# A change to a kernel

A Trainium2 kernel in raw Bass. Each change is traced through the code before it is run; then its result is given, and at the end why.

## The inputs

From the reference program:

~~~python
kernel_name = 'mk_seq_preln_d2_jaxref_r8_7c849b'
~~~

The reference program's inputs, by name, type and shape:

~~~text
L0_attn_x: float32 [2, 1024, 512]
L0_attn_Wq: float32 [512, 512]
L0_attn_Wk: float32 [512, 128]
L0_attn_Wv: float32 [512, 128]
L0_attn_Wo: float32 [512, 512]
L0_ffn_kernel: float32 [512, 512]
L0_ffn_bias: float32 [512]
L1_attn_qkv_w: float32 [12288, 512]
L1_attn_out_w: float32 [512, 4096]
L1_attn_gate_w: float32 [4096, 512]
L1_attn_norm_w: float32 [4096]
L1_ffn_W: float32 [512, 512]
L1_ffn_b: float32 [512]
L1_ffn_A: float32 [64, 512]
L1_ffn_B: float32 [512, 64]
L1_ffn_gate_w: float32 [4, 512]
L1_ffn_gate_b: float32 [4]
~~~

## The kernel

This version passes the check below. Parts that the changes do not touch are left out, as marked.

~~~python
from contextlib import ExitStack
import concourse.bass as bass
from concourse import mybir
F32 = mybir.dt.float32
F32R = mybir.dt.float32r
BF16 = mybir.dt.bfloat16
F16 = mybir.dt.float16
ALU = mybir.AluOpType
ACT = mybir.ActivationFunctionType
AX_X = mybir.AxisListType.X
P = 128
BATCH, SEQ, DIM = 2, 1024, 512
TILES = BATCH * SEQ // P
SEQ_TILES = SEQ // P
KC = DIM // P
HEADS, KV_HEADS, HEAD_DIM = 32, 8, 16
REP = HEADS // KV_HEADS
EPS = 1e-5
# ... lines 19 to 26 left out
class Core:
    def __init__(self, nc, ctx):
        self.nc, self.ctx, self.owned = nc, ctx, []
    def sb(self, name, shape, dt=F32):
        return self.ctx.enter_context(self.nc.sbuf_tensor(name, shape, dt))
    def banks(self):
        whole = self.ctx.enter_context(self.nc.psum_tensor("bank", [P, 8, 512], F32))
        return [whole[:, n, :] for n in range(8)], [whole[:, n:n + 2, :] for n in range(0, 8, 2)]
    def sem(self, name):
        self.owned.append(self.ctx.enter_context(self.nc.semaphore(name)))
        return self.owned[-1]
# ... lines 38 to 42 left out
            def _(pool):
                for sem in sems:
                    pool.sem_inc(sem, 1)
# ... lines 46 to 48 left out
            def _(pool):
                for sem in self.owned:
                    pool.sem_clear(sem)
# ... lines 52 to 55 left out
def layernorm_scales(core, tag, stats, mu, rstd, stats_ready, tiles=slice(0, TILES)):
    nc = core.nc
    tmp = core.sb(f"ln_tmp_{tag}", [P, 4, tiles.stop - tiles.start])
    step = core.sem(f"ln_step_{tag}")
    root = core.sem(f"ln_root_{tag}")
    me, mo = stats[:, tiles, 1], stats[:, tiles, 4]
    ve, vo = stats[:, tiles, 2], stats[:, tiles, 5]
    a, b, var, r = (tmp[:, n, :] for n in range(4))
    def vector(dve):
        n = [0]
        def chain(ins):
            n[0] += 1
            ins.then_inc(step, 1)
            dve.wait_ge(step, n[0])
        stats_ready(dve)
        chain(dve.tensor_tensor(mu[:, tiles], me, mo, ALU.add))
        chain(dve.tensor_scalar(mu[:, tiles], mu[:, tiles], 0.5, None, ALU.mult))
        chain(dve.tensor_tensor(a, me, mo, ALU.subtract))
        chain(dve.tensor_scalar(a, a, 0.5, None, ALU.mult))
        chain(dve.tensor_tensor(a, a, a, ALU.mult))
        chain(dve.tensor_tensor(b, ve, vo, ALU.add))
        chain(dve.tensor_scalar(b, b, 1.0 / DIM, EPS, ALU.mult, ALU.add))
        chain(dve.tensor_tensor(var, a, b, ALU.add))
        dve.wait_ge(root, 1)
        chain(dve.reciprocal(r, a))
        chain(dve.tensor_tensor(b, r, r, ALU.mult))
        chain(dve.tensor_tensor(b, b, var, ALU.mult))
        chain(dve.tensor_scalar(b, b, -0.5, 1.5, ALU.mult, ALU.add))
        chain(dve.tensor_tensor(rstd[:, tiles], r, b, ALU.mult))
    def scalar(act):
# ... lines 86 to 91 stand in the diff
        for c in range(KC):
            core.nc.scalar.copy(hi[:, c, :], raw[:, c, :]).then_inc(ready[0], 1)
    def vector(eng):
        for c in range(KC):
            eng.wait_ge(ready[0], c + 1)
            eng.tensor_tensor(lo[:, c, :], raw[:, c, :], hi[:, c, :], ALU.subtract).then_inc(ready[1], 1)
    return scalar, vector
QKV_TILES = ("v", "qA0", "qB0", "qA1", "qB1", "kAB", "kBA")
BLOCK = 512
BLOCKS = BATCH * SEQ // BLOCK
BLOCK_TILES = BLOCK // P
PARTS = 3
HALF_DIM = HEAD_DIM // 2
Q_ITEMS = 4
ITEMS = Q_ITEMS + 1
STORES = PARTS * ITEMS
V_COLS = HEAD_DIM + 1
# ... lines 109 to 115 stand in the diff
        NP_ = 5
# ... lines 117 to 136 stand in the diff
        w_in = core.sems("qkv_w_in", NT)
        tables_in = core.sems("qkv_tables_in", SEQ // BLOCK)
        sign_in = core.sem("qkv_sign_in")
        w_kept = core.sem("qkv_w_kept")
        w_split = core.sem("qkv_w_split")
        stats_done = core.sem("qkv_stats_done")
        normed = core.sem("qkv_normed")
# ... lines 144 to 146 left out
        projected = core.sem("qkv_projected")
        multiplied = core.sem("qkv_multiplied")
        rotated = core.sem("qkv_rotated")
        staged_h = core.sem("qkv_staged_h")
# ... lines 151 to 167 stand in the diff
        def rotated_tile(item):
            m = item % ITEMS
            return products[m // 2][:, m % 2, :]
        values_T = products[2][:, 3, :]
        def stage(item, part):
            n, m = divmod(item, ITEMS)
            return staged[:, n % 2, m, part, :]
        def stored_before(eng, item):
            n = item // ITEMS
            if n >= 2:
                eng.wait_ge(stored[n % 2], 16 * STORES * (n // 2))
        with nc.Block() as block:
            @block.sync
            def _(sp):
                xv = x_dram.rearrange("b (t p) d -> p (b t) d", p=P)
                def load_x(n):
                    sp.dma_start(X[:, BLOCK_TILES * n:BLOCK_TILES * (n + 1), :],
                                 xv[:, BLOCK_TILES * n:BLOCK_TILES * (n + 1), :]).then_inc(x_in[n], 16)
                def load_tables(h):
# ... lines 187 to 192 stand in the diff
                        load_tables(0)
                        sp.dma_start(sign[:, :], sign_dram).then_inc(sign_in, 16)
                load_x(1)
# ... lines 196 to 215 stand in the diff
                        sp.wait_ge(stored[0], 16 * STORES * 2)
                        for g in range(KEPT):
                            load_group(sp, g)
# ... lines 219 to 224 stand in the diff
                                            w_hi[:, k, :, :].rearrange("p c n -> p (c n)"), ALU.subtract
                                            ).then_inc(w_split, 1)
                for n in range(BLOCKS):
                    for i in range(PAIRS):
                        t = products[i]
                        pool.wait_ge(multiplied, multiplies(n, 2 * i + 2))
                        if i < 2:
                            nc.gpsimd.tensor_tensor(t[:, 0, :], t[:, 0, :], t[:, 2, :], ALU.subtract
                                                    ).then_inc(rotated, 1)
                            nc.gpsimd.tensor_tensor(t[:, 1, :], t[:, 1, :], t[:, 3, :], ALU.add).then_inc(rotated, 1)
                        else:
                            nc.gpsimd.tensor_tensor(t[:, 0, :], t[:, 0, :], t[:, 1, :], ALU.add).then_inc(rotated, 1)
                        for item in items(n, i):
                            pool.wait_ge(staged_h, item + 1)
                            nc.gpsimd.tensor_tensor(rotated_tile(item), rotated_tile(item), stage(item, 0), ALU.subtract
                                                    ).then_inc(rest, 1)
            @block.scalar
            def _(act):
# ... lines 243 to 252 left out
                def high(item):
                    act.wait_ge(rotated, item + 1)
# ... lines 255 to 257 left out
                    nc.scalar.copy(stage(item, 0), rotated_tile(item)).then_inc(staged_h, 1)
                def middle(item):
                    act.wait_ge(rest, item + 1)
                    nc.scalar.copy(stage(item, 1), rotated_tile(item)).then_inc(staged_m, 1)
# ... lines 262 to 267 left out
                def lay_v(n):
                    b, c = divmod(n, SEQ // BLOCK)
                    act.wait_ge(v_turned, n + 1)
                    act.wait_ge(v_set, 1)
                    size = KV_HEADS * SEQ_TILES * V_COLS
                    to = V[:, b * size:(b + 1) * size].rearrange("p (h t d) -> p t h d", t=SEQ_TILES, d=V_COLS)
                    nc.scalar.copy(to[:, BLOCK_TILES * c:BLOCK_TILES * (c + 1), :, 0:HEAD_DIM],
# ... lines 275 to 285 stand in the diff
                normalize(1)
                for s in range(BLOCK_TILES):
                    keep_w(s + 1)
                    high_x(s)
                    if s + 2 < BLOCK_TILES:
                        normalize(s + 2)
                for k in range(BLOCK_TILES + 1, NT):
                    keep_w(k)
                scales[1][1](act)
                for n in range(BLOCKS):
                    more = n + 1 < BLOCKS
                    x = BLOCK_TILES * (n + 1)
                    first = ITEMS * n
# ... lines 299 to 324 left out
                    if n + 2 < BLOCKS:
                        scales[n + 2][1](act)
                high(ITEMS * BLOCKS - 1)
                middle(ITEMS * BLOCKS - 1)
            @block.vector
            def _(dve):
                def count(t):
# ... lines 332 to 341 stand in the diff
                    dve.tensor_tensor(xT_lo[:, n % 2, :, s * P:(s + 1) * P],
                                      ps_x[t % 2][:, :].rearrange("p (c n) -> p c n", n=P),
                                      xT_hi[:, n % 2, :, s * P:(s + 1) * P], ALU.subtract).then_inc(lo_done, 1)
                def multiply(n, k):
                    pair = (k - 1) // 2
                    half = n % (SEQ // BLOCK)
                    t = products[pair]
                    cols = slice(BLOCK * half, BLOCK * (half + 1))
# ... lines 350 to 353 left out
                    src = ps_p[(NT * n + k) % NP_][:, :]
# ... lines 355 to 360 left out
                    for to, table in by:
                        dve.tensor_tensor(t[:, to, :], src, tables[:, table, cols], ALU.mult).then_inc(multiplied, 1)
                def low(item):
                    dve.wait_ge(staged_m, item + 1)
                    dve.tensor_tensor(stage(item, 2), rotated_tile(item), stage(item, 1), ALU.subtract
                                      ).then_inc(staged_l, 1)
                for t in range(BLOCK_TILES):
                    count(t)
                scale(0)
                for t in range(BLOCK_TILES):
                    low_x(t)
# ... lines 372 to 377 stand in the diff
                        if n and k == 3:
                            low(ITEMS * n - 1)
                        multiply(n, k)
                        if k <= BLOCK_TILES:
                            if n + 1 < BLOCKS:
                                low_x(x + k - 1)
                            if n + 2 < BLOCKS:
# ... lines 385 to 394 left out
            def _(pe):
                def transpose_x(t):
                    pe.wait_ge(normed, t + 1)
                    if t >= 2:
                        pe.wait_ge(lo_done, t - 1)
                    for c in range(KC):
                        mm = pe.transpose(ps_x[t % 2][:, c * P:(c + 1) * P], xn[:, t % 2, c * P:(c + 1) * P],
                                          ident_f[:, :])
                    mm.then_inc(transposed, 1)
                def turn_v(n):
                    pe.wait_ge(v_kept, n + 1)
                    if n:
                        pe.wait_ge(v_out, n)
# ... lines 408 to 413 stand in the diff
                    for k in range(NT):
                        i = NT * n + k
                        if k == 0:
                            pe.wait_ge(hi_done, BLOCK_TILES * (n + 1))
                            pe.wait_ge(lo_done, BLOCK_TILES * (n + 1))
# ... lines 419 to 421 left out
                        if j >= 0:
                            if j % NT == 0:
                                pe.wait_ge(v_kept, j // NT + 1)
                            else:
                                pe.wait_ge(multiplied, multiplies(*divmod(j, NT)))
# ... lines 427 to 438 left out
def load_heads(sp, g, QT, KT, Q_dram, K_dram, q_in, k_in):
    slot, at = g % KEPT, 0
    for part, count in ((0, 3), (1, 2), (2, 1)):
        rows = slice(HEAD_DIM * at, HEAD_DIM * (at + count))
        key = K_dram[g, HEAD_DIM * part:HEAD_DIM * (part + 1), :]
        sp.dma_start(KT[rows, slot, :], key.unsqueeze(0).broadcast_to([count, HEAD_DIM, SEQ])).then_inc(k_in[slot], 16)
# ... lines 445 to 451 stand in the diff
        OH = P // HEAD_DIM
        HALF = SEQ_TILES // 2
        WIDE = P // REP
        UNITS = [
# ... lines 456 to 461 left out
        SLOTS = [(0, (0, 1, 2, 3), P), (1, (0, 1, 2, 3), 2 * P), (2, (0, 1), 512), (2, (2, 3), 512),
# ... lines 463 to 479 left out
        ORDER, at = [], 0
# ... lines 481 to 511 left out
        ps_s = pairs[0:2]
        ps_t = [pairs[2][:, 0, :], pairs[2][:, 1, :]]
        ps_oT = [pairs[3][:, 0, :], pairs[3][:, 1, :]]
        room = KC * DIM // (SEQ_TILES * P)
        w_raw = [O[:, room * n:room * (n + 1), :, :].rearrange("p a t n -> p (a t n)").rearrange(
            "p (c n) -> p c n", n=DIM) for n in range(len(prefetch))]
# ... lines 518 to 524 stand in the diff
        max_step = core.sem("att_max_step")
        t_ready = core.sem("att_t_ready")
        e_ready = core.sem("att_e_ready")
        pv_done = core.sem("att_pv_done")
        kept = core.sem("att_kept")
# ... lines 530 to 535 left out
        def columns(slot, q, n, step):
            flat = slot.rearrange("p b n -> p (b n)")
            return flat[:, 0:n * step].rearrange("p (h k) -> p h k", k=step)[:, :, 0:(q + 1) * P]
        with nc.Block() as block:
            @block.sync
            def _(sp):
# ... lines 542 to 547 stand in the diff
                    sp.wait_ge(s_read, IN_S[("turn_max", g)] + 1)
                    sp.dma_start(QT[STACK:ROWS, g % KEPT, :, :].rearrange("m h (q n) -> m h q n", n=P),
                                 mx_T[:, g % 2, :]).then_inc(max_in[g % KEPT], 16)
                    if g >= 1 and g + KEPT - 1 < GROUPS:
                        sp.wait_ge(t_ready, REP * NU * g)
                        load_group(sp, g + KEPT - 1)
                for slot in range(KEPT):
                    uses = len(range(slot, GROUPS, KEPT))
                    for one, each in ((q_in[slot], 48), (k_in[slot], 48), (max_in[slot], 16)):
                        sp.wait_ge(one, each * uses)
            @block.gpsimd
            def _(pool):
                for n, (_, w_hi, w_lo) in enumerate(prefetch):
                    for c in range(KC):
                        pool.wait_ge(w_split, KC * n + c + 1)
                        nc.gpsimd.tensor_tensor(w_lo[:, c, :], w_raw[n][:, c, :], w_hi[:, c, :], ALU.subtract
                                                ).then_inc(w_rest, 1)
                zero = pool.to_reg(0.0)
                for U in range(ALL):
                    pool.wait_ge(e_ready, REP * U + REP)
                    a = 0
                    for key, q, count in UNITS[U % NU]:
                        if key == q:
                            e = E[:, U % RING, :, a:a + P]
                            nc.gpsimd.affine_select(e, e, [[0, REP], [1, P]], ALU.is_ge, zero, base=0,
                                                    channel_multiplier=-1).then_inc(causal, 1)
                        a += count * P
            @block.scalar
            def _(act):
                for n, (_, w_hi, _) in enumerate(prefetch):
# ... lines 578 to 583 stand in the diff
                        i = REP * U + j
                        act.wait_ge(t_ready, i + 1)
                        if j == 0 and U >= RING:
                            act.wait_ge(pv_done, U - RING + 1)
                        nc.scalar.activation(E[:, U % RING, j, :], ps_t[i % 2], ACT.Exp, scale=SCALE
                                             ).then_inc(e_ready, 1)
                    if event[0] == "keep":
                        _, g, half = event
                        act.wait_ge(pv_done, NU * g + HALF_DONE[half] + 1)
                        if g >= 2:
                            act.wait_ge(s_ready, IN_S[("back", g - 2)] + 1)
                        nc.scalar.copy(oT[:, g % 2, half, :], ps_oT[half]).then_inc(kept, 1)
            @block.vector
            def _(dve):
                def max_parts(g, step):
                    slot, base = g % 2, STEPS * g
                    m, rest, part = mx[:, slot, :, :], mx_rest[:, slot, :, :], mx_part[:, slot, :, :, :]
                    if step == 0:
# ... lines 602 to 604 left out
                        dve.tensor_copy(part[:, 0, :, :], m).then_inc(max_step, 1)
                    else:
                        dve.wait_ge(max_step, base + step)
                        if step == 2:
                            dve.tensor_copy(part[:, 1, :, :], rest).then_inc(max_step, 1)
# ... lines 610 to 616 stand in the diff
                    n = IN_S[event]
                    slot = ps_s[n % 2]
                    dve.wait_ge(s_ready, n + 1)
                    if event[0] == "max":
                        _, g, k = event
                        q, heads, step = SLOTS[k]
# ... lines 623 to 634 left out
                    if event[0] == "back":
                        g = event[1]
                        acc = slot.rearrange("p b n -> p (b n)").rearrange("p (q h c) -> p q h c", h=REP, c=WIDE)
                        if g == 0:
                            dve.wait_ge(w_rest, KC * len(prefetch))
                        if g >= 1:
                            dve.wait_ge(s_read, IN_S[("back", g - 1)] + 1)
                        dve.reciprocal(o_den[:, :, :], acc[:, :, :, HEAD_DIM]).then_inc(den_ready, 1)
                        dve.wait_ge(den_ready, g + 1)
                        first = REP * g % OH * HEAD_DIM
                        to = O[:, REP * g // OH, :, first:first + REP * HEAD_DIM]
                        dve.tensor_tensor(to.rearrange("p q (h d) -> p q h d", d=HEAD_DIM), acc[:, :, :, 0:HEAD_DIM],
                                          o_den[:, :, :].unsqueeze(3).broadcast_to([P, SEQ_TILES, REP, HEAD_DIM]),
                                          ALU.mult).then_inc(s_read, 1)
            @block.tensor
            def _(pe):
                def scores_for_max(slot, g, k):
                    q, heads, step = SLOTS[k]
                    flat = slot.rearrange("p b n -> p (b n)")
                    for h, j in enumerate(heads):
                        for a in range(0, (q + 1) * P, 512):
                            b = min(a + 512, (q + 1) * P)
                            to, diagonal = h * step, b == (q + 1) * P
# ... lines 658 to 677 left out
                def times_v(U):
# ... lines 679 to 682 left out
                    for key, q, count in UNITS[u]:
# ... lines 684 to 687 left out
                        first = (SEQ_TILES * g + key) * V_COLS
                        for j in range(REP):
                            mm = pe.matmul(ps_oT[half][WIDE * j:WIDE * (j + 1), c:c + b - a], V[:, first:first + WIDE],
                                           E[:, U % RING, j, a:b], start=(key == 0), stop=(u == HALF_DONE[half]),
# ... lines 692 to 698 stand in the diff
                        slot = ps_s[n % 2]
                        if n >= 2:
                            pe.wait_ge(s_read, n - 1)
                    if event[0] == "max":
                        _, g, k = event
                        if k == 0:
                            pe.wait_ge(k_in[g % KEPT], 48 * (g // KEPT + 1))
                            pe.wait_ge(q_in[g % KEPT], 48 * (g // KEPT + 1))
                        scores_for_max(slot, g, k)
                    if event[0] == "turn_max":
                        g = event[1]
                        pe.wait_ge(max_step, STEPS * (g + 1))
                        pe.transpose(max_rows(slot), mx_part[:, g % 2, :, :, :].rearrange("p m h q -> p (m h q)"),
                                     ident_b[:, :]).then_inc(s_ready, 1)
# ... lines 713 to 724 left out
def project_tiles(nc, banks, tag, X, w_hi, w_lo, ident_f, stats_out, source=None, stats_in=None, bias=None):
    with ExitStack() as ctx:
        core = Core(nc, ctx)
# ... lines 728 to 730 left out
        normed = core.sem(f"{tag}_normed")
# ... lines 732 to 739 left out
        if ln:
            mu = core.sb(f"{tag}_mu", [P, TILES])
            rstd = core.sb(f"{tag}_rstd", [P, TILES])
            xn = core.sb(f"{tag}_xn", [P, 2, DIM])
# ... lines 744 to 748 left out
        with nc.Block() as block:
            @block.sync
            def _(sp):
                if bias is not None:
                    sp.dma_start(bias_all[:, :], bias.unsqueeze(0).broadcast_to([P, DIM])).then_inc(bias_in, 16)
                    sp.wait_ge(bias_in, 16)
            @block.gpsimd
            def _(pool):
                if bias is not None:
                    pool.wait_ge(bias_in, 16)
                    for t in range(TILES):
                        pool.wait_ge(added, t + 1)
                        nc.gpsimd.tensor_tensor(X[:, t, :], X[:, t, :], bias_all[:, :], ALU.add).then_inc(biased, 1)
            @block.scalar
            def _(act):
                if ln:
                    ln_scalar(act)
                for t in range(TILES):
                    act.wait_ge(transposed, t + 1)
                    if t >= 2:
                        act.wait_ge(projected, t - 1)
                    nc.scalar.copy(xT_hi[:, t % 2, :], ps_xT[t % 2][:, :]).then_inc(hi_done, 1)
            @block.vector
            def _(dve):
                if ln:
                    ln_vector(dve)
                def normalize(t):
                    if t >= 2:
                        dve.wait_ge(transposed, t - 1)
                    dve.tensor_scalar(xn[:, t % 2, :], X[:, t, :], mu[:, t:t + 1], rstd[:, t:t + 1],
                                      ALU.subtract, ALU.mult).then_inc(normed, 1)
                def count(t):
                    dve.wait_ge(biased if bias is not None else added, t + 1)
                    dve.bn_stats(stats_out[:, t, :], X[:, t, :]).then_inc(counted, 1)
                for s in range(-2, TILES + 2):
                    if ln and s + 2 < TILES:
                        normalize(s + 2)
                    if 0 <= s + 1 < TILES:
# ... lines 787 to 790 left out
                        dve.tensor_tensor(xT_lo[:, t % 2, :], ps_xT[t % 2][:, :], xT_hi[:, t % 2, :],
                                          ALU.subtract).then_inc(lo_done, 1)
                    if 0 <= s - 1 < TILES:
                        t = s - 1
                        dve.wait_ge(projected, t + 1)
                        if ln:
                            dve.wait_ge(normed, t + 1)
                        dve.tensor_tensor(X[:, t, :], X[:, t, :], ps_y[t % 2][:, :], ALU.add).then_inc(added, 1)
# ... lines 799 to 801 left out
            def _(pe):
                def transpose_x(t):
                    if ln:
                        pe.wait_ge(normed, t + 1)
                    if t >= 2:
                        pe.wait_ge(lo_done, t - 1)
                    for c in range(KC):
                        mm = pe.transpose(ps_xT[t % 2][:, c * P:(c + 1) * P], source(t)[:, c, :], ident_f[:, :])
                    mm.then_inc(transposed, 1)
                transpose_x(0)
                transpose_x(1)
                for t in range(TILES):
                    pe.wait_ge(lo_done, t + 1)
                    if t >= 2:
                        pe.wait_ge(added, t - 1)
                    n = 0
                    for x, w in passes((xT_hi, xT_lo), (w_hi, w_lo)):
                        for c in range(KC):
                            mm = pe.matmul(ps_y[t % 2][:, :], x[:, t % 2, c * P:(c + 1) * P], w[:, c, :],
                                           start=(n == 0), stop=(n == 3 * KC - 1))
                            n += 1
                    mm.then_inc(projected, 1)
                    if t + 2 < TILES:
                        transpose_x(t + 2)
def normalize_transposed(core, ps_xT, b, X, mu, rstd, xn, xT_hi, xT_lo, stats, ident_f, lo_done):
    tag = f"l1n{b}"
    nc = core.nc
    normed = core.sem(f"{tag}_normed")
# ... lines 830 to 832 left out
    def scalar(act):
        ln_scalar(act)
        for t in range(SEQ_TILES):
            act.wait_ge(transposed, t + 1)
            nc.scalar.copy(xT_hi[:, :, t * P:(t + 1) * P],
                           ps_xT[t % 4][:, :].rearrange("p (c n) -> p c n", n=P)).then_inc(hi_done, 1)
    def vector(dve):
        ln_vector(dve)
        for s in range(SEQ_TILES + 1):
            if s < SEQ_TILES:
                t = SEQ_TILES * b + s
                if s >= 2:
                    dve.wait_ge(transposed, s - 1)
                dve.tensor_scalar(xn[:, s % 2, :], X[:, t, :], mu[:, t:t + 1], rstd[:, t:t + 1],
                                  ALU.subtract, ALU.mult).then_inc(normed, 1)
            if s >= 1:
                t = s - 1
                dve.wait_ge(hi_done, t + 1)
                dve.tensor_tensor(xT_lo[:, :, t * P:(t + 1) * P],
                                  ps_xT[t % 4][:, :].rearrange("p (c n) -> p c n", n=P),
                                  xT_hi[:, :, t * P:(t + 1) * P], ALU.subtract).then_inc(lo_done, 1)
# ... lines 854 to 863 left out
def linear_attend_buffers(core, kT, qd):
# ... lines 865 to 882 left out
    scales = core.sb("l1_scales", [P, L1_PAIR, 2])
# ... lines 884 to 888 left out
def linear_attend_semaphores(core):
# ... lines 890 to 910 left out
    root = core.sem("l1_root")
# ... lines 912 to 916 left out
def linear_attend(nc, banks, buffers, sems, b, X, mu, rstd, xT_hi, xT_lo, qkv_w, out_w, gate_w, norm_w, decay,
                  q_decay_dram, scales_dram, stats_in, stats_out, ident_f, next_loads):
    tag = f"l1a{b}"
    with ExitStack() as ctx:
        core = Core(nc, ctx)
        HP = L1_PAIR
# ... lines 923 to 926 left out
        CH = C // H
# ... lines 928 to 933 left out
        ORDER = ([("v", t) for t in range(3)] + [("fill", ROW_FILLS)] + [("v", t) for t in range(3, 6)]
# ... lines 935 to 944 left out
        NP_, NA, NY = L1_BANKS
        RMS_STEPS = 6
# ... lines 947 to 993 left out
        with nc.Block() as block:
            @block.sync
            def _(sp):
                def load_raw(turn, n):
                    kind, h = FILL_OF[n]
                    src = gate_w[turn, h] if kind == "g" else qkv_w[turn, h, "qkv".index(kind)]
# ... lines 1000 to 1067 left out
            def _(act):
# ... lines 1069 to 1082 left out
                with act.Fori(TURNS * b, TURNS * (b + 1)) as it:
                    owed = None
                    for event in ORDER:
                        kind = event[0]
                        if event in IN_P:
                            n = IN_P.index(event)
                            act.wait_ge(p_ready, p_count(it, n))
                            if kind == "v":
                                to, src, func = v[:, event[1], :], ps_p[n % NP_][:, 0:HP * P], ACT.Silu
# ... lines 1092 to 1125 left out
            def _(dve):
# ... lines 1127 to 1196 left out
                step = [RMS_STEPS * b]
# ... lines 1198 to 1201 left out
                var, r, t1 = rms[:, 0, :], rms[:, 2, :], rms[:, 3, :]
# ... lines 1203 to 1213 left out
            def _(pe):
# ... lines 1215 to 1222 left out
                with pe.Fori(TURNS * b, TURNS * (b + 1)) as it:
                    for event in ORDER:
# ... lines 1225 to 1281 left out
                        if kind == "out":
# ... lines 1283 to 1285 left out
                            for c in chunks:
                                pairs = [(v[:, c, h * P:(h + 1) * P], sc[:, chunk(c)])]
# ... lines 1288 to 1301 left out
def routed_ffn(nc, banks, X, w_raw, a_raw, lb_raw, raw_in, b_dram, gate_b_dram, out_dram, stats_in, ident_f):
    with ExitStack() as ctx:
        core = Core(nc, ctx)
# ... lines 1305 to 1311 left out
        bias = core.sb("ffn1_bias", [P, DIM])
        gate_b = core.sb("ffn1_gate_b", [P, NR])
        mu = core.sb("ffn1_mu", [P, TILES])
        rstd = core.sb("ffn1_rstd", [P, TILES])
        xn = core.sb("ffn1_xn", [P, 2, DIM])
# ... lines 1317 to 1335 left out
        normed = core.sem("ffn1_normed")
# ... lines 1337 to 1349 left out
        stored = core.sem("ffn1_stored")
        ROUTE = 11
        ln_vector, ln_scalar = layernorm_scales(core, "ffn1", stats_in, mu, rstd, lambda dve: None)
        with nc.Block() as block:
            @block.sync
            def _(sp):
                sp.dma_start(bias[:, :], b_dram.unsqueeze(0).broadcast_to([P, DIM])).then_inc(bias_in, 16)
                sp.dma_start(gate_b[:, :], gate_b_dram.unsqueeze(0).broadcast_to([P, NR])).then_inc(bias_in, 16)
                out_v = out_dram.rearrange("b (t p) d -> p (b t) d", p=P)
                for t in range(0, TILES, 2):
                    sp.wait_ge(finished, t + 2)
                    sp.dma_start(out_v[:, t:t + 2, :], X[:, t:t + 2, :]).then_inc(stored, 16)
                sp.wait_ge(stored, 16 * TILES // 2)
            @block.gpsimd
            def _(pool):
                pool.wait_ge(bias_in, 32)
                for t in range(TILES):
                    pool.wait_ge(normed, t + 1)
                    nc.gpsimd.tensor_tensor(X[:, t, :], X[:, t, :], bias[:, :], ALU.add).then_inc(biased, 1)
# ... lines 1369 to 1404 left out
            def _(dve):
# ... lines 1406 to 1411 left out
                step = [0]
# ... lines 1413 to 1471 left out
                for s in range(-1, TILES + 1):
                    t = s + 1
                    if t < TILES:
# ... lines 1475 to 1477 left out
                        dve.tensor_tensor(xT_lo[:, t % 2, :], ps_xT[t % 2][:, :], xT_hi[:, t % 2, :],
                                          ALU.subtract).then_inc(lo_done, 1)
# ... lines 1480 to 1488 left out
            def _(pe):
# ... lines 1490 to 1504 left out
                def transpose_x(t):
                    pe.wait_ge(normed, t + 1)
# ... lines 1507 to 1517 left out
                def turn_lora(t):
                    if t >= 0:
# ... lines 1520 to 1522 left out
                        pe.transpose(ps_lT[0:MAX_R, 0:P], lora[:, t % 2, :], ident_f[:, :]).then_inc(lora_turned, 1)
# ... lines 1524 to 1551 left out
def l1_constants():
# ... lines 1553 to 1562 left out
    scales = np.stack([k_decay.T, np.broadcast_to(np.exp(-slope * P), (P, L1_HEADS))], -1)
    pairs = L1_HEADS // 2
# ... lines 1565 to 1569 left out
def preln_layers(nc, ins, out):
    Q_dram = nc.dram_tensor("query_parts", (BATCH * HEADS, PARTS * HEAD_DIM, SEQ), BF16, kind="Internal").ap()
    K_dram = nc.dram_tensor("key_parts", (BATCH * KV_HEADS, PARTS * HEAD_DIM, SEQ), BF16, kind="Internal").ap()
    with ExitStack() as ctx:
        core = Core(nc, ctx)
        banks, pairs = core.banks()
        X = core.sb("X", [P, TILES, DIM])
        ident_f = core.sb("identity_f32", [P, P])
        ident_b = core.sb("identity_bf16", [P, P], BF16)
# ... lines 1579 to 1597 stand in the diff
            E = part.sb("att_exp", [P, 5, REP, 512])
            QT = part.sb("att_QT", [ROWS, KEPT, REP, SEQ], BF16)
            KT = part.sb("att_KT", [ROWS, KEPT, SEQ], BF16)
            stored = part.sems("parts_stored", 2)
            q_in = part.sems("att_q_in", KEPT)
# ... lines 1603 to 1615 stand in the diff
            project_tiles(nc, banks, "ffn0", X, *w_ffn0, ident_f, stats[1], stats_in=stats[0],
                          bias=ins["L0_ffn_bias"])
        kT = core.sb("l1_kT", [P, L1_PAIR, SEQ])
        qd = core.sb("l1_qd", [P, SEQ])
        w_raw = kT[:, :, :].rearrange("p h (o d) -> p (h o) d", d=DIM)
        a_raw = qd[0:RANKS[-1] + len(RANKS), 0:DIM]
# ... lines 1622 to 1626 left out
        with ExitStack() as layer1:
            part = Core(nc, layer1)
# ... lines 1629 to 1631 left out
            sems = linear_attend_semaphores(part)
            mu, rstd = (part.sb(f"l1_{name}", [P, TILES]) for name in ("mu", "rstd"))
            for b in range(BATCH):
                linear_attend(nc, banks, buffers, sems, b, X, mu, rstd, xT_hi, xT_lo, ins["L1_attn_qkv_w"],
# ... lines 1636 to 1648 left out
def l0_columns(wq, wk, wv):
# ... lines 1650 to 1653 left out
    tiles = [wv, q[:, 0, :, :, 0], q[:, 0, :, :, 1], q[:, 1, :, :, 0], q[:, 1, :, :, 1], k, k[:, :, ::-1, :]]
# ... lines 1655 to 1685 left out
~~~

## The check

Each version is built for the chip and then run in the instruction-level simulator with its race detector on. The run must end, and the outputs must be finite and agree with the reference within bounds. A version can fail by a data race, a semaphore race, a deadlock, NaN or inf, wrong values, a read of memory that it has not written, or a refusal by the build. The simulator fills memory that was never written with NaN and refuses most reads of bytes that still belong to an earlier tile.

## Change 1, to the kernel above

~~~diff
--- before.py
+++ after.py
@@ -86,6 +86,42 @@
         act.wait_ge(step, 8)
         nc.scalar.activation(a, var, ACT.Sqrt).then_inc(root, 1)
     return vector, scalar
+def row_scales(core, tag, stats, tiles):
+    nc = core.nc
+    n = tiles.stop - tiles.start
+    tmp = core.sb(f"rows_tmp_{tag}", [P, 8, n])
+    rstd = core.sb(f"rows_rstd_{tag}", [P, n])
+    offset = core.sb(f"rows_offset_{tag}", [P, n])
+    step = core.sem(f"rows_step_{tag}")
+    root = core.sem(f"rows_root_{tag}")
+    scaled = core.sem(f"rows_scaled_{tag}")
+    me, mo = stats[:, tiles, 1], stats[:, tiles, 4]
+    ve, vo = stats[:, tiles, 2], stats[:, tiles, 5]
+    d, both, v, e, var, std, r, t = (tmp[:, k, :] for k in range(8))
+    def vector(dve):
+        dve.tensor_tensor(d, me, mo, ALU.subtract).then_inc(step, 1)
+        dve.tensor_tensor(both, me, mo, ALU.add).then_inc(step, 1)
+        dve.tensor_tensor(v, ve, vo, ALU.add).then_inc(step, 1)
+        dve.wait_ge(step, 3)
+        dve.scalar_tensor_tensor(e, d, DIM / 4, d, ALU.mult, ALU.mult).then_inc(step, 1)
+        dve.wait_ge(step, 4)
+        dve.tensor_tensor(e, e, v, ALU.add).then_inc(step, 1)
+        dve.wait_ge(step, 5)
+        dve.tensor_scalar(var, e, 1.0 / DIM, EPS, ALU.mult, ALU.add).then_inc(step, 1)
+        dve.wait_ge(root, 1)
+        dve.reciprocal(r, std).then_inc(step, 1)
+        dve.wait_ge(step, 7)
+        dve.tensor_tensor(t, r, r, ALU.mult).then_inc(step, 1)
+        dve.wait_ge(step, 8)
+        dve.scalar_tensor_tensor(t, t, -0.5, var, ALU.mult, ALU.mult).then_inc(step, 1)
+        dve.wait_ge(step, 9)
+        dve.scalar_tensor_tensor(rstd[:, :], t, 1.5, r, ALU.add, ALU.mult).then_inc(step, 1)
+        dve.wait_ge(step, 10)
+        dve.scalar_tensor_tensor(offset[:, :], both, -0.5, rstd[:, :], ALU.mult, ALU.mult).then_inc(scaled, 1)
+    def scalar(act):
+        act.wait_ge(step, 6)
+        nc.scalar.activation(std, var, ACT.Sqrt).then_inc(root, 1)
+    return vector, scalar, scaled, rstd, offset
 def split_weight(core, tag, raw, hi, lo, loaded, count, ready):
     def scalar(eng):
         eng.wait_ge(loaded, count)
@@ -109,7 +145,24 @@
 KEPT = 3
 STACK = 6 * HEAD_DIM
 ROWS = STACK + MAX_PARTS
-def project_qkv(nc, banks, x_dram, w_dram, tables_dram, sign_dram, X, V, ident_f, Q_dram, K_dram, room, load_group, stored):
+def store_part(sp, item, part, staged, Q_dram, K_dram, stored):
+    n, m = divmod(item, ITEMS)
+    b, c = divmod(n, SEQ // BLOCK)
+    cols = slice(BLOCK * c, BLOCK * (c + 1))
+    at = HEAD_DIM * part
+    if m < Q_ITEMS:
+        first = HEADS * b + HEADS // 2 * (m // 2)
+        at += HALF_DIM * (m % 2)
+        to = Q_dram[first:first + HEADS // 2, at:at + HALF_DIM, cols]
+    else:
+        to = K_dram[KV_HEADS * b:KV_HEADS * (b + 1), at:at + HEAD_DIM, cols]
+    sp.dma_start(to, staged[:, n % 2, m, part, :]).then_inc(stored[n % 2], 16)
+def staged_tiles(room):
+    flat = room.rearrange("p s j n -> p (s j n)")
+    return flat[:, 0:ITEMS * PARTS * BLOCK].bitcast(BF16).rearrange("p (s m r n) -> p s m r n", s=2, m=ITEMS, r=PARTS)
+LATE_ITEMS = range(ITEMS * (BLOCKS - 1), ITEMS * BLOCKS)
+def project_qkv(nc, banks, x_dram, w_dram, tables_dram, sign_dram, constants, X, V, KT, ident_f, ident_b, mask_f, mask_s,
+                Q_dram, K_dram, room, load_group, stored):
     with ExitStack() as ctx:
         core = Core(nc, ctx)
         NT = len(QKV_TILES)
@@ -117,20 +170,17 @@
         PAIRS = 3
         flat = room.rearrange("p s j n -> p (s j n)")
         STAGED = ITEMS * PARTS * BLOCK
-        staged = flat[:, 0:STAGED].bitcast(BF16).rearrange("p (s m r n) -> p s m r n", s=2, m=ITEMS, r=PARTS)
+        staged = staged_tiles(room)
         W_RAW = flat[:, STAGED // 2:STAGED // 2 + NT * DIM].rearrange("p (k n) -> p k n", n=DIM)
         w_hi = core.sb("qkv_w_hi", [P, NT, KC, P], F32R)
         w_lo = core.sb("qkv_w_lo", [P, NT, KC, P], F32R)
         tables = core.sb("rope_tables", [P, 2, SEQ])
         stats = core.sb("qkv_stats", [P, TILES, 6])
-        mu = core.sb("qkv_mu", [P, TILES])
-        rstd = core.sb("qkv_rstd", [P, TILES])
         xn = core.sb("qkv_xn", [P, 2, DIM])
         xT_hi = core.sb("qkv_xT_hi", [P, 2, KC, BLOCK], F32R)
         xT_lo = core.sb("qkv_xT_lo", [P, 2, KC, BLOCK], F32R)
         products = [core.sb(f"rope_products{n}", [P, 4, BLOCK]) for n in range(2)]
         products.append(flat[:, STAGED:STAGED + 4 * BLOCK].rearrange("p (k n) -> p k n", n=BLOCK))
-        offset = core.sb("qkv_offset", [P, TILES])
         sign = core.sb("rope_sign", [P, 1])
         ps_x, ps_p, ps_v = banks[0:2], banks[2:2 + NP_], banks[7]
         x_in = core.sems("qkv_x_in", BLOCKS)
@@ -151,17 +201,17 @@
         rest = core.sem("qkv_rest")
         staged_m = core.sem("qkv_staged_m")
         staged_l = core.sem("qkv_staged_l")
-        offset_done = core.sem("qkv_offset_done")
         v_kept = core.sem("qkv_v_kept")
         v_turned = core.sem("qkv_v_turned")
         v_out = core.sem("qkv_v_out")
         v_set = core.sem("qkv_v_set")
+        constants_in = core.sem("qkv_constants_in")
+        constants_cast = core.sem("qkv_constants_cast")
         MULTIPLIES = 10
         def multiplies(n, k):
             return MULTIPLIES * n + (2 * k if k <= Q_ITEMS else 2 * Q_ITEMS + k - Q_ITEMS)
-        scales = [layernorm_scales(core, f"qkv{n}", stats, mu, rstd,
-                                   lambda dve, n=n: dve.wait_ge(stats_done, BLOCK_TILES * (n + 1)),
-                                   slice(BLOCK_TILES * n, BLOCK_TILES * (n + 1))) for n in range(BLOCKS)]
+        scales = [row_scales(core, f"qkv{n}", stats, slice(BLOCK_TILES * n, BLOCK_TILES * (n + 1)))
+                  for n in range(BLOCKS)]
         def items(n, i):
             first = ITEMS * n + 2 * i
             return range(first, first + (2 if i < 2 else 1))
@@ -187,6 +237,8 @@
                     sp.dma_start(tables[:, :, BLOCK * h:BLOCK * (h + 1)], tables_dram[:, :, BLOCK * h:BLOCK * (h + 1)]
                                  ).then_inc(tables_in[h], 16)
                 load_x(0)
+                for to, src in zip((ident_f[:, :], mask_f[:, :]), constants):
+                    sp.dma_start(to, src).then_inc(constants_in, 16)
                 for k in range(NT):
                     sp.dma_start(W_RAW[:, k, :], w_dram[k]).then_inc(w_in[k], 16)
                     if k == 1:
@@ -196,20 +248,10 @@
                 load_tables(1)
                 load_x(2)
                 load_x(3)
-                for item in range(ITEMS * BLOCKS):
-                    n, m = divmod(item, ITEMS)
-                    b, c = divmod(n, SEQ // BLOCK)
-                    cols = slice(BLOCK * c, BLOCK * (c + 1))
+                for item in range(LATE_ITEMS.start):
                     for part, ready in enumerate((staged_h, staged_m, staged_l)):
                         sp.wait_ge(ready, item + 1)
-                        at = HEAD_DIM * part
-                        if m < Q_ITEMS:
-                            first = HEADS * b + HEADS // 2 * (m // 2)
-                            at += HALF_DIM * (m % 2)
-                            to = Q_dram[first:first + HEADS // 2, at:at + HALF_DIM, cols]
-                        else:
-                            to = K_dram[KV_HEADS * b:KV_HEADS * (b + 1), at:at + HEAD_DIM, cols]
-                        sp.dma_start(to, stage(item, part)).then_inc(stored[n % 2], 16)
+                        store_part(sp, item, part, staged, Q_dram, K_dram, stored)
                     if item == ITEMS * (BLOCKS // BATCH + 1) - 1:
                         for one in stored[1:]:
                             sp.wait_ge(one, 16 * STORES)
@@ -219,6 +261,7 @@
             @block.gpsimd
             def _(pool):
                 nc.gpsimd.memset(V[:, :], 1.0).then_inc(v_set, 1)
+                nc.gpsimd.memset(KT[STACK:ROWS, :, :], -1.0).then_inc(v_set, 1)
                 for k in range(NT):
                     pool.wait_ge(w_kept, k + 1)
                     nc.gpsimd.tensor_tensor(w_lo[:, k, :, :].rearrange("p c n -> p (c n)"), W_RAW[:, k, :],
@@ -275,11 +318,13 @@
                                    ps_v[:, :].rearrange("p (t h d) -> p t h d", t=BLOCK_TILES, d=HEAD_DIM)
                                    ).then_inc(v_out, 1)
                 def normalize(t):
-                    act.wait_ge(offset_done, t // BLOCK_TILES + 1)
+                    _, _, scaled, rstd, offset = scales[t // BLOCK_TILES]
+                    k = t % BLOCK_TILES
+                    act.wait_ge(scaled, 1)
                     if t >= 2:
                         act.wait_ge(transposed, t - 1)
-                    nc.scalar.activation(xn[:, t % 2, :], X[:, t, :], ACT.Identity, bias=offset[:, t:t + 1],
-                                         scale=rstd[:, t:t + 1]).then_inc(normed, 1)
+                    nc.scalar.activation(xn[:, t % 2, :], X[:, t, :], ACT.Identity, bias=offset[:, k:k + 1],
+                                         scale=rstd[:, k:k + 1]).then_inc(normed, 1)
                 scales[0][1](act)
                 keep_w(0)
                 normalize(0)
@@ -332,10 +377,8 @@
                     dve.wait_ge(x_in[t // BLOCK_TILES], 16)
                     dve.bn_stats(stats[:, t, :], X[:, t, :]).then_inc(stats_done, 1)
                 def scale(n):
-                    tiles = slice(BLOCK_TILES * n, BLOCK_TILES * (n + 1))
+                    dve.wait_ge(stats_done, BLOCK_TILES * (n + 1))
                     scales[n][0](dve)
-                    dve.scalar_tensor_tensor(offset[:, tiles], mu[:, tiles], -1.0, rstd[:, tiles], ALU.mult, ALU.mult
-                                             ).then_inc(offset_done, 1)
                 def low_x(t):
                     n, s = divmod(t, BLOCK_TILES)
                     dve.wait_ge(hi_done, t + 1)
@@ -372,6 +415,9 @@
                 for t in range(BLOCK_TILES):
                     count(BLOCK_TILES + t)
                 scale(1)
+                for to, src in ((ident_b, ident_f), (mask_s, mask_f)):
+                    dve.wait_ge(constants_in, 32)
+                    dve.tensor_copy(to[:, :], src[:, :]).then_inc(constants_cast, 1)
                 for n in range(BLOCKS):
                     x = BLOCK_TILES * (n + 1)
                     for k in range(1, NT):
@@ -408,6 +454,7 @@
                     for s in range(BLOCK_TILES):
                         mm = pe.transpose(ps_v[:, s * P:(s + 1) * P], values_T[:, s * P:(s + 1) * P], ident_f[:, :])
                     mm.then_inc(v_turned, 1)
+                pe.wait_ge(constants_in, 32)
                 for t in range(BLOCK_TILES):
                     transpose_x(t)
                 for n in range(BLOCKS):
@@ -445,7 +492,8 @@
         sp.dma_start(QT[rows, slot, :, :], Q_dram[REP * g:REP * (g + 1), 0:HEAD_DIM * count, :].rearrange("h r n -> r h n")
                      ).then_inc(q_in[slot], 16)
         at += count
-def softmax_attend(nc, pairs, stored, prefetch, E, V, O, QT, KT, load_group, q_in, k_in, ident_f, ident_b, mask_s):
+def softmax_attend(nc, pairs, stored, prefetch, E, V, O, QT, KT, Q_dram, K_dram, load_group, q_in, k_in, ident_f, ident_b,
+                   mask_s):
     with ExitStack() as ctx:
         core = Core(nc, ctx)
         GROUPS = BATCH * KV_HEADS
@@ -518,7 +566,6 @@
         w_in = core.sems("att_w_in", len(prefetch))
         w_split = core.sem("att_w_split")
         w_rest = core.sem("att_w_rest")
-        ones_set = core.sem("att_ones_set")
         max_in = core.sems("att_max_in", KEPT)
         s_ready = core.sem("att_s_ready")
         s_read = core.sem("att_s_read")
@@ -542,6 +589,9 @@
                 for n, (weight, _, _) in enumerate(prefetch):
                     sp.dma_start(w_raw[n][:, :, :], weight.rearrange("(c p) n -> p c n", p=P)
                                  ).then_inc(w_in[n], 16)
+                for item in LATE_ITEMS:
+                    for part in range(PARTS):
+                        store_part(sp, item, part, staged_tiles(E), Q_dram, K_dram, stored)
                 for one in stored:
                     sp.wait_ge(one, 16 * STORES * BLOCKS // 2)
                 for g in range(GROUPS):
@@ -578,6 +628,8 @@
                     act.wait_ge(w_in[n], 16)
                     for c in range(KC):
                         nc.scalar.copy(w_hi[:, c, :], w_raw[n][:, c, :]).then_inc(w_split, 1)
+                for one in stored:
+                    act.wait_ge(one, 16 * STORES * BLOCKS // 2)
                 for event in ORDER:
                     if event[0] == "score":
                         _, U, j = event
@@ -610,7 +662,6 @@
                         else:
                             dve.tensor_tensor(rest if step == 1 else part[:, 2, :, :], m if step == 1 else rest,
                                               part[:, step // 2, :, :], ALU.subtract).then_inc(max_step, 1)
-                dve.memset(KT[STACK:ROWS, :, :], -1.0).then_inc(ones_set, 1)
                 for event in ORDER:
                     if event not in IN_S:
                         continue
@@ -692,7 +743,6 @@
                                            skip_group_check=True)
                         a = b
                     mm.then_inc(pv_done, 1)
-                pe.wait_ge(ones_set, 1)
                 for event in ORDER:
                     if event in IN_S:
                         n = IN_S[event]
@@ -1579,19 +1629,6 @@
         mask_s = core.sb("mask_query_key", [P, P], BF16)
         stats = [core.sb(f"stats{n}", [P, TILES, 6]) for n in range(2)]
         masks = core.sb("masks_f32", [P, 1, P])
-        constants_in = core.sem("constants_in")
-        constants_cast = core.sem("constants_cast")
-        with nc.Block() as block:
-            @block.sync
-            def _(sp):
-                for to, name in ((ident_f[:, :], "ident_f"), (masks[:, 0, :], "mask_s")):
-                    sp.dma_start(to, ins[name]).then_inc(constants_in, 16)
-            @block.vector
-            def _(dve):
-                dve.wait_ge(constants_in, 32)
-                for to, src in ((ident_b, ident_f[:, :]), (mask_s, masks[:, 0, :])):
-                    dve.tensor_copy(to[:, :], src).then_inc(constants_cast, 1)
-                dve.wait_ge(constants_cast, 2)
         with ExitStack() as layer0:
             part = Core(nc, layer0)
             V = part.sb("V_columns", [P, BATCH * KV_HEADS * SEQ_TILES * V_COLS + P // REP - V_COLS])
@@ -1603,13 +1640,14 @@
             k_in = part.sems("att_k_in", KEPT)
             def load_group(sp, g):
                 load_heads(sp, g, QT, KT, Q_dram, K_dram, q_in, k_in)
-            project_qkv(nc, banks, ins["L0_attn_x"], ins["L0_attn_qkv"], ins["rope"], ins["rope_sign"], X, V, ident_f, Q_dram,
-                        K_dram, E, load_group, stored)
+            project_qkv(nc, banks, ins["L0_attn_x"], ins["L0_attn_qkv"], ins["rope"], ins["rope_sign"],
+                        (ins["ident_f"], ins["mask_s"]), X, V, KT, ident_f, ident_b, masks[:, 0, :], mask_s, Q_dram, K_dram,
+                        E, load_group, stored)
             wo = [part.sb(f"wo_{name}", [P, KC, DIM], F32R) for name in ("hi", "lo")]
             w_ffn0 = [part.sb(f"ffn0_{name}", [P, KC, DIM], F32R) for name in ("hi", "lo")]
             O = part.sb("attention_out", [P, BATCH * KC, SEQ_TILES, P])
             prefetch = [(ins["L0_attn_Wo"], *wo), (ins["L0_ffn_kernel"], *w_ffn0)]
-            softmax_attend(nc, pairs, stored, prefetch, E, V, O, QT, KT, load_group, q_in, k_in, ident_f, ident_b,
+            softmax_attend(nc, pairs, stored, prefetch, E, V, O, QT, KT, Q_dram, K_dram, load_group, q_in, k_in, ident_f, ident_b,
                            mask_s)
             project_tiles(nc, banks, "wo", X, *wo, ident_f, stats[0],
                           source=lambda t: O[:, KC * (t // SEQ_TILES):KC * (t // SEQ_TILES + 1), t % SEQ_TILES, :])
~~~

### Trace

1. Hunks in order.
- a. New `row_scales`: per-block `tmp` [P,8,4], `rstd`, `offset` [P,4]; semaphores `step`, `root`, `scaled`.
- b. New `store_part`, `staged_tiles`, `LATE_ITEMS` = range(15,20); `project_qkv` gains arguments.
- c. `staged` built through the helper; `mu`, `rstd`, `offset`, `offset_done` removed; `constants_in`, `constants_cast` added; `scales` uses `row_scales`.
- d. SP loads `ident_f` and `mask_f` after `load_x(0)`.
- e. The SP store loop covers items 0..14 only.
- f. Pool memsets `KT[STACK:ROWS]` to -1 and increments `v_set`.
- g. `normalize` waits on `scaled`, column `k`; `scale` waits on `stats_done`.
- h. DVE casts `ident_b`, `mask_s`; PE waits `constants_in` 32.
- i. `softmax_attend`: SP stores items 15..19 from `E`; ACT waits on `stored`; `ones_set`, the DVE memset and PE's wait go.
- j. The constants block in `preln_layers` goes; the calls are updated.

2. Arithmetic of `row_scales`. Old: var = ((me-mo)/2)² + (ve+vo)/DIM + EPS. New: e = d·128·d + v, var = e/512 + EPS = d²/4 + v/512 + EPS. Equal. Old: rstd = r·(1.5 - 0.5·r²·var). New: t = r², t = (t·-0.5)·var, rstd = (t+1.5)·r. Equal. Old offset = -mu·rstd with mu = (me+mo)/2; new (both·-0.5)·rstd. Equal up to rounding.

3. Ordering in `row_scales`. `step` runs d=1, both=2, v=3, e=4, e+v=5, var=6, r=7, t=8, t=9, rstd=10. Each reader is preceded by a wait: 3 before e, 4, 5, then ACT `act.wait_ge(step, 6)` before Sqrt, `dve.wait_ge(root, 1)` before the reciprocal, then 7, 8, 9, 10. `var` is read at step 9 after waits past 6. `both` is read after wait 10. Only DVE increments `step`, and each wait names the count of all increments issued so far. `stats` is covered by `dve.wait_ge(stats_done, BLOCK_TILES * (n + 1))`, the same wait as the removed lambda: 4, 8, 12, 16. All operands are fp32 SBUF starting at partition 0, and `scalar_tensor_tensor` with an immediate on DVE has two tensor streams.

4. `normalize(t)`: t=0 gives block 0, k=0; t=6 gives block 1, k=2; t=15 gives block 3, k=3. `act.wait_ge(scaled, 1)` follows the `offset` write, which itself followed wait 10 on `rstd`. Each block owns its `scaled`, incremented once. A cycle? The ACT side `scales[n][1]` still needs DVE's `scale(n)` to have begun, and DVE still waits only on `root`; the cross-engine shape is unchanged, so no new cycle forms.

5. Constants. Two DMAs share `constants_in`, and every waiter asks for the full 32. The Trainium skill, "DMA: Bandwidth & Descriptors", says only the full count means landed; 32 is the full count of both. PE's first `ident_f` read follows `pe.wait_ge(constants_in, 32)`. DVE's copies follow the same wait and write `ident_b` and `mask_s`, which no printed line of this block reads. Their readers lie in `softmax_attend`. The removed block carried `dve.wait_ge(constants_cast, 2)`; now nothing waits on that semaphore. The order therefore rests on the block boundary and on later DVE work: the `multiply` and `low` instructions come behind the copies on a strict FIFO queue. Unwaited increments at a block end also occur for `counted`/`added` tails, and the Trainium skill does not say what a block end guarantees.

6. `v_set`. Pool now runs `nc.gpsimd.memset(V[:, :], 1.0).then_inc(v_set, 1)` and then `nc.gpsimd.memset(KT[STACK:ROWS, :, :], -1.0).then_inc(v_set, 1)`. The waiter in `lay_v` is unchanged: `act.wait_ge(v_set, 1)`, then a copy into `V`. Can the second increment meet the wait? The Trainium skill, "GPSIMD Engine Reference", says consecutive Pool instructions are no barrier between cores: each core starts the next instruction when its own share is done. It also says an instruction completes only when all eight cores signal, idle cores included. Each core handles the V memset before the KT memset, so the KT memset cannot complete until every core has passed its V share. Value 1 then implies the V memset. Both increments come from one engine, once each, so the wait is met by the first. The value going to 2 later is harmless to a `>=` wait. A residual doubt stays about write drain order between the two, and this is the loosest new line.

7. KT memset. `STACK` = 96, so the partitions start at 96, a quadrant start; BF16 SBUF is legal for GpSimd. `load_group` writes KT rows 0..47, 48..79, 80..95 (counts 3, 2, 1 × 16), disjoint from 96 upward. The reader is PE in the next block; `pe.wait_ge(ones_set, 1)` is gone. A chain exists as well: Pool's later `rest` increments lead through ACT `middle`, DVE `low`, SP's `sp.wait_ge(ready, item + 1)`, the group loads and PE's `k_in` wait.

8. Store counts in `project_qkv`. Items 0..14 are blocks 0, 1, 2. `stored[0]` receives blocks 0 and 2: 30 stores, 480. `stored[1]` receives block 1: 240. At item == 5·(2+1)-1 = 14, SP waits `stored[1]` ≥ 240 and `stored[0]` ≥ 480; both are reachable, and item 14 is still inside the loop, so groups 0..2 (batch 0, blocks 0 and 1) load as before. `stored_before` for n=2 waits `stored[0]` ≥ 240, and for n=3 `stored[1]` ≥ 240; neither needs the late items. `stored[1]` now stops at 240 in this block, an exact target.

9. Late stores. Block 3 uses stage slot 1 of `E`, rebuilt by `staged_tiles(E)`, the same view since `room` is `E`. The stores carry no `staged_h/m/l` wait; their writers finished in the previous block. The kernel's other cross-block hand-offs show what the boundary must give: `O` is written by DVE in `softmax_attend` and read by `transpose_x` with `ln` false under no wait. SP then waits each `stored` ≥ 16·15·4//2 = 480; `stored[1]` goes 240 → 480 with 15 stores. It belongs to `part`, so it survives the block. Batch-1 groups (g ≥ 8) load after that wait.

10. Is `E` overwritten while the late stores read it? Stage slot 1 covers fp32 columns 3840..7679 of 10240. Writers of `E` are ACT's Exp and Pool's `affine_select`. ACT now has `act.wait_ge(one, 16 * STORES * BLOCKS // 2)` ahead of its event loop. Pool waits on `e_ready`, which follows the Exp. PE reads `E` behind these. ACT's new wait depends only on SP DMAs issued without waits, so it cannot join a cycle. The `w_raw` loads go to `O`, apart from `E`. Lines 38 to 42, 46 to 48 and 52 to 55 are left out.

11. Space: four sets of 40 floats replace `mu`, `rstd`, `offset` and four `ln_tmp`; two semaphores per block grow to three. Small.

12. Weighing. Arithmetic matches, counts close, and the overwrite of `E` is closed by ACT's wait on `stored`. The riskiest new accesses are the late stores from `E`, resting on the block boundary and that wait, and the shared `v_set`, resting on per-core order on Pool. No fault is certain; a semaphore race on `v_set` is the main remaining possibility. The forecast is a pass.

Verdict before the run: it passes the check (chance of passing: 72 in 100).

### Result

The version failed with a data race.

~~~text
RaceCondition: Serialization hazard (Pool instruction with Q7 core 6 writing SBUF partitions 96-111 then Pool instruction with Q7 core 0 writing SBUF partitions 96-111): the earlier instruction is Pool instruction #5 and engine Pool is only synchronized with Pool instructions through #4 when the current instruction issues; two Q7 cores both reading, or both writing, the same 16 SBUF partitions at the same time can corrupt data and hang the Pool engine (seen on trn2 hardware). Make the Pool engine wait for the earlier instruction's completion before it issues the current one.
Earlier instruction:
I-180 :  PL Memset out=[dt.float32@V_columns_set:[[2191, 128], [1, 2191]]] mode=Const constant=1065353216  update:S[qkv_v_set]++1
Current instruction:
I-181 :  PL Memset out=[dt.bfloat16@att_KT_set+294912:[[3072, 3], [1, 3072]]] mode=Const constant=49024  update:S[qkv_v_set]++1
~~~

## Trying a fix

The message sets Pool instruction #5, the memset of `V` (I-180), against the memset of `KT[STACK:ROWS]` (I-181). A Pool instruction counts its Q7 cores from the start partition of its operand. `V` starts at 0, so core 6 writes partitions 96-111; `KT[STACK:ROWS]` starts at `STACK` = 96, so core 0 writes there. Pool issues I-181 synchronized only through #4. The added `KT` memset line set this off. The same slip follows it: the first `w_lo` subtraction, presumably on all 128 partitions, has core 6 write 96-111 again, and `w_kept` says nothing of the `KT` memset. If that memset stays in its place on Pool, a repair must make Pool wait for completion on both sides of it, by a wait or an explicit drain. `v_set` already counts both, so waits at 1 and 2 suffice and the memset stays on Pool.

~~~diff
--- before.py
+++ after.py
@@ -262,5 +262,7 @@
             def _(pool):
                 nc.gpsimd.memset(V[:, :], 1.0).then_inc(v_set, 1)
+                pool.wait_ge(v_set, 1)
                 nc.gpsimd.memset(KT[STACK:ROWS, :, :], -1.0).then_inc(v_set, 1)
+                pool.wait_ge(v_set, 2)
                 for k in range(NT):
                     pool.wait_ge(w_kept, k + 1)
~~~

Each wait names exactly the increments Pool has issued, so neither can deadlock. The second increment now comes after the first, which also keeps `act.wait_ge(v_set, 1)` in `lay_v` sound. No count or space changes. What remains is a fault the early stop hid: the unwaited `constants_cast`, or the late stores from `E`, which rest on the block boundary. `O` already crosses a boundary without a wait, so a pass is likely. Chance of passing: 85 in 100.

The patched version passed the check.

The run confirms that the two waits cure the fault; the patched version was not run on a chip. The try calls the unwaited `constants_cast` or the late stores from `E` a fault that remains; neither failed the check. No run tested the first wait without `pool.wait_ge(v_set, 2)`, and the lines that increment `w_kept` are left out, so the need for the second wait, against the first `w_lo` subtraction, is not proven. The patch gives up overlap between the `KT` memset and the Pool instructions on either side. Moving that memset to DVE, where it ran before, is another possible cure.

## Why change 1 failed

The bytes differ; the hazard is per 16-partition group: two Q7 cores must not both write, or both read, one group at once, as the message states. The Trainium skill, "GPSIMD Engine Reference", says a core starts the next instruction once its own share is done. Before the change the `KT` memset ran on DVE and every printed Pool operand in this block started at partition 0. The message reports corruption and hangs on trn2 hardware, so a chip is at risk too.

The trace in hindsight. Step 6 stood on the right pair but asked only whether the second increment could meet `act.wait_ge(v_set, 1)`: "Each core handles the V memset before the KT memset". It cited the no-barrier warning, used it only for the semaphore, and never asked whether the two memsets could overlap on one partition group. Step 7 named the start at 96, passed the operand with "BF16 SBUF is legal for GpSimd" and went on to the readers of `KT`, without asking which core writes those partitions in each instruction. The printed sign was a Pool instruction starting at partition 96, directly behind a 128-partition Pool write, with no `pool.wait_ge` between.

The `v_set` semaphore doubt of steps 6 and 12 was not the fault reported; the patched version keeps `act.wait_ge(v_set, 1)` and both increments, though its first new wait also orders those increments. Step 5 cites `added` as unwaited at a block end, yet with a bias Pool waits on it for every tile, and without one `count` waits on it (the calls of `count` are not printed). The counts of steps 3, 8, 9 and 10 recount correctly.

To carry over. When a compute instruction is added to or moved onto GpSimd, count its Q7 cores from the start partition of its operand. Where it and another Pool instruction have different cores both read, or both write, the same 16 partitions, check that Pool waits for the earlier one's completion before it issues the later one, even where the tensors differ.
